# A change to a kernel

A Trainium2 kernel in raw Bass. Each change is traced through the code before it is run; then its result is given, and at the end why.

## The reference

~~~python
import numpy as np
import jax
import jax.numpy as jnp
def _softmax(x, axis=-1):
    return jax.nn.softmax(x, axis=axis)
def _gelu(x):
    return jax.nn.gelu(x, approximate=True)
def _silu(x):
    return jax.nn.silu(x)
def _sigmoid(x):
    return jax.nn.sigmoid(x)
def _layernorm(x, axis=-1, eps=1e-05):
    m = jnp.mean(x, axis=axis, keepdims=True)
    v = jnp.var(x, axis=axis, keepdims=True)
    return (x - m) / jnp.sqrt(v + eps)
def _scatter_add(tgt, idx, src, axis=0):
    return tgt.at[idx].add(src)
def _segment_sum(src, seg, n):
    return jax.ops.segment_sum(src, seg, n)
kernel_name = 'mk_vit_tower_d1_tok_img768_r4_a660a4'
def setup_inputs(seed: int=0):
    np.random.seed(seed)
    _w = jnp.asarray
    def _rec_inputs():
        import jax
        import jax.numpy as jnp
        _rk = jax.random.key(seed)
        x = -0.00016672 + 0.999947 * jax.random.normal(jax.random.fold_in(_rk, 1), (64, 3, 96, 96), jnp.float32)
        return x
    x = _rec_inputs()
    def _L0_tok_setup():
        import jax, jax.numpy as jnp
        import numpy as np
        P = 16
        EMBED_DIM = 192
        key = jax.random.key(seed)
        k1, k2 = jax.random.split(key)
        x = jax.random.normal(k1, (64, 3, 96, 96), dtype=jnp.float32)
        W = jax.random.normal(k2, (3 * P * P, EMBED_DIM), dtype=jnp.float32) * (1.0 / np.sqrt(3 * P * P))
        return {'x': x, 'W': W}
    _L0_tok_all = _L0_tok_setup()
    _L0_tok_in = {k: v for k, v in _L0_tok_all.items() if k in ('W',)}
    del _L0_tok_all
    def _L0_attn_setup():
        import jax, jax.numpy as jnp
        import numpy as np
        import math
        N_EMBED = 192
        N_HEAD = 12
        BLOCK_SIZE = 512
        B, T = (4, 512)
        key = jax.random.key(seed)
        ks = jax.random.split(key, 5)
        x = jax.random.normal(ks[0], (B, T, N_EMBED), dtype=jnp.float32)
        s = 1.0 / math.sqrt(N_EMBED)
        W_attn = jax.random.uniform(ks[1], (3 * N_EMBED, N_EMBED), minval=-s, maxval=s, dtype=jnp.float32)
        b_attn = jax.random.uniform(ks[2], (3 * N_EMBED,), minval=-s, maxval=s, dtype=jnp.float32)
        W_o = jax.random.uniform(ks[3], (N_EMBED, N_EMBED), minval=-s, maxval=s, dtype=jnp.float32)
        b_o = jax.random.uniform(ks[4], (N_EMBED,), minval=-s, maxval=s, dtype=jnp.float32)
        return {'x': x, 'W_attn': W_attn, 'b_attn': b_attn, 'W_o': W_o, 'b_o': b_o}
    _L0_attn_all = _L0_attn_setup()
    _L0_attn_in = {k: v for k, v in _L0_attn_all.items() if k in ('W_attn', 'b_attn', 'W_o', 'b_o')}
    del _L0_attn_all
    def _L0_ffn_setup():
        import jax, jax.numpy as jnp
        import numpy as np
        E, C, F, K = (8, 192, 768, 2)
        key = jax.random.key(seed)
        k0, k1, k2, k3 = jax.random.split(key, 4)
        B, T = (8, 512)
        return {'x': jax.random.normal(k0, (B, T, C), jnp.float32), 'router_w': jax.random.normal(k1, (E, C), jnp.float32) * 0.02, 'w1': jax.random.normal(k2, (E, C, F), jnp.float32) * 0.02, 'b1': jnp.zeros((E, F), jnp.float32), 'w2': jax.random.normal(k3, (E, F, C), jnp.float32) * 0.02, 'b2': jnp.zeros((E, C), jnp.float32)}
    _L0_ffn_all = _L0_ffn_setup()
    _L0_ffn_in = {k: v for k, v in _L0_ffn_all.items() if k in ('router_w', 'w1', 'b1', 'w2', 'b2')}
    del _L0_ffn_all
    return {'x': x, 'L0_tok_W': _L0_tok_in['W'], 'L0_attn_W_attn': _L0_attn_in['W_attn'], 'L0_attn_b_attn': _L0_attn_in['b_attn'], 'L0_attn_W_o': _L0_attn_in['W_o'], 'L0_attn_b_o': _L0_attn_in['b_o'], 'L0_ffn_router_w': _L0_ffn_in['router_w'], 'L0_ffn_w1': _L0_ffn_in['w1'], 'L0_ffn_b1': _L0_ffn_in['b1'], 'L0_ffn_w2': _L0_ffn_in['w2'], 'L0_ffn_b2': _L0_ffn_in['b2']}
def reference(x, L0_tok_W, L0_attn_W_attn, L0_attn_b_attn, L0_attn_W_o, L0_attn_b_o, L0_ffn_router_w, L0_ffn_w1, L0_ffn_b1, L0_ffn_w2, L0_ffn_b2):
    import jax
    import jax.numpy as jnp
    def _L0_tok_ref(x, W):
        import jax, jax.numpy as jnp
        import numpy as np
        P = 16
        EMBED_DIM = 192
        B, C, H, Wd = x.shape
        xp = x.reshape(B, C, H // P, P, Wd // P, P)
        xp = jnp.transpose(xp, (0, 2, 4, 3, 5, 1))
        xp = xp.reshape(B, H // P * (Wd // P), P * P * C)
        return jnp.einsum('bnd,de->bne', xp, W)
    def _L0_attn_ref(x, W_attn, b_attn, W_o, b_o):
        import jax, jax.numpy as jnp
        import numpy as np
        import math
        N_EMBED = 192
        N_HEAD = 12
        BLOCK_SIZE = 512
        B, T = (4, 512)
        Bsz, Tlen, C = x.shape
        hd = C // N_HEAD
        qkv = x @ W_attn.T + b_attn
        q, k, v = jnp.split(qkv, 3, axis=2)
        q = q.reshape(Bsz, Tlen, N_HEAD, hd).transpose(0, 2, 1, 3)
        k = k.reshape(Bsz, Tlen, N_HEAD, hd).transpose(0, 2, 1, 3)
        v = v.reshape(Bsz, Tlen, N_HEAD, hd).transpose(0, 2, 1, 3)
        att = jnp.einsum('bhqd,bhkd->bhqk', q, k) * (1.0 / math.sqrt(hd))
        causal = jnp.tril(jnp.ones((Tlen, Tlen), dtype=bool))
        att = jnp.where(causal[None, None], att, -jnp.inf)
        att = jax.nn.softmax(att, axis=-1)
        y = jnp.einsum('bhqk,bhkd->bhqd', att, v)
        y = y.transpose(0, 2, 1, 3).reshape(Bsz, Tlen, C)
        return y @ W_o.T + b_o
    def _L0_ffn_ref(x, router_w, w1, b1, w2, b2):
        import jax, jax.numpy as jnp
        import numpy as np
        E, C, F, K = (8, 192, 768, 2)
        B, T, Cc = x.shape
        flat = x.reshape(-1, Cc)
        logits = flat @ router_w.T
        probs = jax.nn.softmax(logits.astype(jnp.float32), axis=-1)
        top_w, top_i = jax.lax.top_k(probs, K)
        top_w = (top_w / top_w.sum(-1, keepdims=True)).astype(x.dtype)
        out = jnp.zeros_like(flat)
        for e in range(E):
            w_e = jnp.sum(top_w * (top_i == e), axis=-1)[:, None]
            h = jax.nn.gelu(flat @ w1[e] + b1[e], approximate=False)
            out = out + w_e * (h @ w2[e] + b2[e])
        return out.reshape(B, T, Cc)
    h = _L0_tok_ref(x, L0_tok_W)
    h = h + _L0_attn_ref(_layernorm(h, axis=-1), L0_attn_W_attn, L0_attn_b_attn, L0_attn_W_o, L0_attn_b_o)
    h = h + _L0_ffn_ref(_layernorm(h, axis=-1), L0_ffn_router_w, L0_ffn_w1, L0_ffn_b1, L0_ffn_w2, L0_ffn_b2)
    return h
_drawn_inputs = setup_inputs
def setup_inputs(seed=0):
    import zlib
    import numpy as np
    out = dict(_drawn_inputs(seed))
    spreads = {'L0_ffn_b1': (0.0, 0.374), 'L0_ffn_b2': (0.0, 0.1)}
    factors = {}
    for name, (base, spread) in spreads.items():
        noise = np.random.default_rng([zlib.crc32(name.encode()), seed]).standard_normal(out[name].shape)
        drawn = base * np.exp(spread * noise) if base else spread * noise
        out[name] = jnp.asarray(drawn.astype(out[name].dtype))
    for name, factor in factors.items():
        out[name] = (out[name] * factor).astype(out[name].dtype)
    return out
~~~

## The kernel

This version passes the check below. Parts that the changes do not touch are left out, as marked.

~~~python
from contextlib import ExitStack
import numpy as np
import concourse.bass as bass
from concourse import mybir
F32 = mybir.dt.float32
F16 = mybir.dt.float16
BF16 = mybir.dt.bfloat16
U32 = mybir.dt.uint32
ALU = mybir.AluOpType
ACT = mybir.ActivationFunctionType
AX = mybir.AxisListType
B, CIN, IMG, PATCH = 64, 3, 96, 16
SIDE = IMG // PATCH
T = SIDE * SIDE
C, HEADS = 192, 12
HD = C // HEADS
E, F = 8, 768
DTOK = CIN * PATCH * PATCH
KT = DTOK // 128
TI = 3
TT = TI * T
NT = -(-B // TI)
HC = C // 2
HH = HEADS // 2
GH = 3
NG = HEADS // GH
KEYS = GH * T
GC = GH * HD
VC = GC + GH
FC = F // 128
LAST = B * T - (NT - 1) * TT
TOPK = 2
ST_ = 128
NS = TOPK * B * T // ST_ + E - 1
ROW = C + 4
TOKEN, FIRST, GAP, SECOND = range(C, ROW)
DUMP = ST_
S_X, S_W = 2.0 ** 8, 2.0 ** 10
S_XW = S_X * S_W
S_Q, S_V, S_P, S_G = 2.0 ** 6, 2.0 ** 8, 2.0 ** 12, 2.0 ** 6
EPS = 1e-5
PRODUCTS = [(0, 0), (0, 1), (1, 0)]
CR = 2
def DONE(t):
    return t + 1 + CR
def FREE2(t):
    return t + 1
def ADDED(n):
    return 16 * n
def FREE1(t):
    return t + CR
def build(nc, xt, wtok, wqkv, wo, wr, w1, w2, idf, idh, selq, causal, selv, hmask, vmask, vones, eid,
          before, tileno, tokens, real, empty, slots, out):
    ds = bass.ds
    ctx = ExitStack()
    with ctx:
        def sb(name, shape, dt=F32):
            return ctx.enter_context(nc.sbuf_tensor(name, shape, dt))
        def sem(name):
            return ctx.enter_context(nc.semaphore(name))
        H = sb("H", [TT, NT * C])
        XN = sb("XN", [HC + 1, NT * 4 * TT], F16)
        W1 = [sb(f"W1{p}", [HC + 1, E * 2 * F], F16) for p in "hl"]
        W2E = FC * C + C
        W2 = [sb(f"W2{p}", [128, E * W2E], F16) for p in "hl"]
        ST = sb("ST", [TT, NT * 6])
        MEAN = sb("MEAN", [TT, NT])
        VAR = sb("VAR", [TT, NT])
        DM = sb("DM", [TT, NT])
        SCALE = sb("SCALE", [128, 1])
        RS = sb("RS", [TT, NT])
        EPSV = sb("EPSV", [TT, 1])
        ONE = sb("ONE", [1, 128], F16)
        IDF = sb("IDF", [128, 128])
        IDH = sb("IDH", [128, 128], F16)
        SELQ = sb("SELQ", [T, TT], BF16)
        CAUS = sb("CAUS", [T, T], BF16)
        SELV = sb("SELV", [TT, TI * KEYS], F16)
        HM = sb("HM", [HC, HH * TT], F16)
        VM = sb("VM", [KEYS, C])
        VO = sb("VO", [KEYS, GH], F16)
        EID = sb("EID", [TT, E])
        WA = [sb(f"WA{p}", [HC + 1, 2 * 3 * C], F16) for p in "hl"]
        WO = [sb(f"WO{p}", [HC + 1, 2 * C], F16) for p in "hl"]
        WR = [sb(f"WR{p}", [HC, 2 * E], F16) for p in "hl"]
        WSTG = sb("WSTG", [128, 2 * F])
        REG = sb("REG", [128, max(6 * KT * TT, NT * ROW)])
        XW = KT * TT
        XHL = REG[:, 4 * XW:6 * XW].bitcast(F16)
        Y = [REG[0:TT, p * NT * C // 2:(p + 1) * NT * C // 2].bitcast(F16) for p in range(2)]
        RB = REG[0:TT, 0:NT * ROW]
        RBH = RB.bitcast(F16)
        KW = 2 * HH * TT
        KBR = sb("KBR", [128, 2 * KW])
        KB = [KBR[0:HC, p * KW:(p + 1) * KW].bitcast(F16) for p in range(2)]
        WT = [KBR[:, p * KT * C // 2:(p + 1) * KT * C // 2].bitcast(F16) for p in range(2)]
        cut = [0]
        def after(cols):
            cut[0] += cols
            return KBR[:, cut[0] - cols:cut[0]]
        XR = [after(C) for _ in range(2)]
        XM = [after(ROW - C) for _ in range(2)]
        YO = [after(C) for _ in range(2)]
        IDX = [after(1).bitcast(U32) for _ in range(2)]
        MATCH = [after(1) for _ in range(2)]
        GATE = [after(1) for _ in range(2)]
        BEFORE = after(64).bitcast(F16)[0:TT]
        ONES = after(64).bitcast(F16)[0:TT]
        TILENO, TOKENS, REAL = after(NS), after(NT)[0:TT], after(1)[0:TT]
        EXPF, EXPI = after(NS), after(NS).bitcast(mybir.dt.int32)
        PASSED = after(NS * (E - 1))
        CNTI = after(E).bitcast(mybir.dt.int32)
        CUM = [after(2 * E) for _ in range(2)]
        START = after(E)
        JUNK, JUNK2 = after(1), after(1)[0:1]
        DW = TI * (TT + T)
        PTR = sb("PTR", [128, 2 * NG * DW])
        PT = [PTR[0:KEYS, p * NG * DW:(p + 1) * NG * DW].bitcast(F16) for p in range(2)]
        SMALL = [(wtok, WT, 128, KT * C), (wqkv, WA, HC + 1, 6 * C), (wo, WO, HC + 1, 2 * C), (wr, WR, HC, 2 * E)]
        RAW, at = [], 0
        for _, _, rows, cols in SMALL:
            RAW.append(PTR[0:rows, at:at + cols])
            at += cols
        G = PTR[:, 0:2 * F]
        GP = [PTR[:, (2 + p) * F:(3 + p) * F].bitcast(F16) for p in range(2)]
        XF = sb("XF", [TT, 2 * C])
        XP = sb("XP", [TT, 2 * 2 * C], F16)
        QM = [sb(f"QM{p}", [HC, 2 * 2 * DW], F16) for p in "hl"]
        KP = [sb(f"KP{p}", [HC, 2 * 2 * TT], F16) for p in "hl"]
        VP = [sb(f"VP{p}", [TT, 2 * C], F16) for p in "hl"]
        VB = [sb(f"VB{p}", [KEYS, 2 * TI * NG * VC], F16) for p in "hl"]
        LG = VB[0][:, 0:2 * NT * E].bitcast(F32)
        MX = sb("MX", [TT, 2 * HEADS])
        PR = sb("PR", [TT, 2 * HEADS * T])
        RD = sb("RD", [TT, 2 * HEADS])
        YF = sb("YF", [TT, 2 * C])
        YT = sb("YT", [HC + 1, 2 * 4 * ST_], F16)
        M8 = PR[:, 0:NT * E]
        I8 = PR[:, NT * E:2 * NT * E].bitcast(U32)
        OH = [WSTG[0:TT, n * NT * E:(n + 1) * NT * E] for n in range(2)]
        OWN = [WSTG[0:TT, (2 + n) * NT * E:(3 + n) * NT * E] for n in range(2)]
        SLOTS = WSTG[0:TT, 4 * NT * E:5 * NT * E]
        CHOSEN = WSTG[0:TT, 5 * NT * E:5 * NT * E + NT * E // 2].bitcast(F16)
        RT = PR[:, 2 * NT * E:2 * NT * E + 8 * NT]
        SLOTI = PR[:, 2 * NT * E + 8 * NT:2 * NT * E + 10 * NT].bitcast(U32)
        PSA = ctx.enter_context(nc.psum_tensor("PSA", [128, 8 * 512], F32))
        def bank(n, rows, cols, dt=F32):
            v = PSA[0:rows, n * 512:(n + 1) * 512]
            return (v.bitcast(dt) if dt != F32 else v)[:, 0:cols]
# ... lines 150 to 165 left out
        yt_mm, yt_done, op_mm, h2_done, st2_done, mv2_done = [sem(n) for n in ("yt_mm", "yt_done", "op_mm", "h2_done", "st2_done", "mv2_done")]
# ... lines 167 to 170 left out
        b2_in = sem("b2_in")
        w_in = [sem(f"w_in{n}") for n in range(2)]
        w_scaled, w_hi, w_lo = sem("w_scaled"), sem("w_hi"), sem("w_lo")
        later_in, ones_set, empty_in, h_stored = sem("later_in"), sem("ones_set"), sem("empty_in"), sem("h_stored")
        rank_mm, count, dispatched = sem("rank_mm"), sem("count"), sem("dispatched")
        rows_in = [sem(f"rows_in{n}") for n in range(2)]
        meta_in = [sem(f"meta_in{n}") for n in range(2)]
        match_done, gate_done, xr_mm, xt_done = sem("match_done"), sem("gate_done"), sem("xr_mm"), sem("xt_done")
        up_mm, gelu_done, gh_done, gl_done, down_mm, y_done = [sem(n) for n in ("up_mm", "gelu_done", "gh_done", "gl_done", "down_mm", "y_done")]
        y_added, add_turn = sem("y_added"), sem("add_turn")
        CONSTS = [(IDF, idf), (IDH, idh), (SELQ, selq), (CAUS, causal), (SELV, selv), (HM, hmask), (VM, vmask), (VO, vones), (EID, eid)]
        LATER = [(BEFORE, before), (TILENO, tileno), (TOKENS, tokens), (REAL, real)]
        ROUTED = 15
        FILLS = 12
        block = ctx.enter_context(nc.Block())
        def xs(slot, k):
            return REG[:, (2 * slot + k) * XW:(2 * slot + k + 1) * XW]
        def xhl(u, p):
            return XHL[:, (2 * u + p) * XW:(2 * u + p + 1) * XW]
        def htile(t):
            return H[:, ds(t * C, C)]
        def xn(t, p, c):
            return XN[:, ds(t * (4 * TT) + (2 * p + c) * TT, TT)]
        def diag(buf, u, n):
            return buf[:, u * n * DW:(u + 1) * n * DW].rearrange("p (b q) -> p b q", q=TT + T)[:, :, 0:T]
        def kbd(p, u):
            return KB[p][:, u * KW:(u + 1) * KW]
        def vbd(p, u):
            return VB[p][:, u * TI * NG * VC:(u + 1) * TI * NG * VC]
        def heads(ap):
            return ap.rearrange("p (h k) -> p h k", h=HEADS)
        def row_part(N, t, u, at, cols):
            return XP[:, u * 2 * C + at:u * 2 * C + at + cols] if N is N1 else RBH[:, ds(t * (2 * ROW) + at, cols)]
        PIECES = 2 * E
# ... lines 205 to 207 left out
        OP_STEPS = PIECES // 2 - W2_STEPS
        def w1_piece(work, i, u):
            at = (i * 2 + u) * F
            work(i * 2 + u, u, W1, at, WSTG[0:HC + 1, u * F:(u + 1) * F])
        def w2_piece(work, i, u):
            at = (i * 2 + u) * (W2E // 2)
            work(i * 2 + (u + PIECES), u, W2, at, WSTG[:, u * F:u * F + W2E // 2])
        @block.sync
        def _(sp):
            def patches(pair, slot):
                sp.dma_start(REG[:, slot * 2 * XW:(slot + 1) * 2 * XW].rearrange("p (t c) -> p t c", t=2),
                             xt[ds(pair * 2, 2), :, :].rearrange("t p c -> p t c")).then_inc(x_in[slot], 16)
            sp.dma_start(RAW[0], wtok).then_inc(raw_in[0], 16)
            patches(0, 0)
            patches(1, 1)
            for n in range(1, len(SMALL)):
                sp.dma_start(RAW[n], SMALL[n][0]).then_inc(raw_in[n], 16)
            for dst, src in CONSTS:
                sp.dma_start(dst[:, :], src).then_inc(const_in, 16)
            LOOPED = (NT // 2 - 3) // 2
            with sp.Fori(0, LOOPED) as i:
                for slot in range(2):
                    sp.wait_ge(xl_done, i * 4 + (2 * slot + 2 + CR))
                    patches(i * 2 + (2 + slot), slot)
            for pair in range(2 + 2 * LOOPED, NT // 2):
                sp.wait_ge(xl_done, 2 * (pair - 1) + CR)
                patches(pair, pair % 2)
            with sp.Fori(0, PIECES // 2) as i:
                for u in range(2):
                    sp.wait_ge(w_lo, i * 2 + (u + 1))
                    sp.dma_start(WSTG[0:HC + 1, u * F:(u + 1) * F], w1[:, ds((i * 2 + u) * F, F)]).then_inc(w_in[u], 16)
            with sp.Fori(0, PIECES // 2) as i:
                for u in range(2):
                    sp.wait_ge(w_lo, i * 2 + (PIECES + u + 1))
                    sp.dma_start(WSTG[:, u * F:u * F + W2E // 2], w2[:, ds((i * 2 + u) * (W2E // 2), W2E // 2)]).then_inc(w_in[u], 16)
            sp.dma_start(slots.rearrange("(n p) c -> p n c", p=ST_), empty.unsqueeze(1).to_broadcast([ST_, NS, ROW])).then_inc(empty_in, 16)
            sp.wait_ge(h2_done, DONE(NT - 1))
            sp.dma_start(out[0:(NT - 1) * TT, :].rearrange("(t p) c -> p t c", p=TT),
                         H[:, 0:(NT - 1) * C].rearrange("p (t c) -> p t c", c=C)).then_inc(h_stored, 16)
            sp.dma_start(out[(NT - 1) * TT:B * T, :], H[0:LAST, (NT - 1) * C:NT * C]).then_inc(h_stored, 16)
            sp.dma_start(out[B * T:B * T + DUMP, :], empty[:, 0:C]).then_inc(h_stored, 16)
            sp.wait_ge(s_mm, DONE(NT - 1))
            for dst, src in LATER:
                sp.dma_start(dst, src).then_inc(later_in, 16)
            sp.wait_ge(dispatched, 16 * TOPK * NT)
            sp.wait_ge(empty_in, 16)
            def load_rows(s, u, free):
                at = ds(s * ST_, ST_)
                if free:
                    sp.wait_ge(xr_mm, FREE2(s))
                sp.dma_start(XR[u], slots[at, 0:C]).then_inc(rows_in[u], 16)
                if free:
                    sp.wait_ge(gate_done, FREE2(s))
                sp.dma_start(XM[u], slots[at, C:ROW]).then_inc(meta_in[u], 16)
            load_rows(0, 0, False)
            load_rows(1, 1, False)
            with sp.Fori(0, (NS - 3) // 2) as i:
                for u in range(2):
                    load_rows(i * 2 + (2 + u), u, True)
            load_rows(NS - 1, 0, True)
            sp.wait_ge(h_stored, 48)
            sp.wait_ge(y_added, ADDED(NS))
        @block.gpsimd
        def _(gp):
            for s in (kbl_done, yl_done):
# ... lines 273 to 277 left out
            for n, (dst, value) in enumerate(fills):
                if n:
                    gp.wait_ge(consts_set, n)
                nc.gpsimd.memset(dst, value).then_inc(consts_set, 1)
            gp.wait_ge(consts_set, len(fills))
            gp.wait_ge(const_in, 16 * len(CONSTS))
            nc.gpsimd.tensor_copy(VB[0][:, :].rearrange("p (n c) -> p n c", c=VC)[:, :, GC:VC],
# ... lines 285 to 289 left out
            def piece_low(n, u, to, at, raw):
                gp.wait_ge(w_hi, n + 1)
                nc.gpsimd.tensor_tensor(to[1][0:raw.shape[0], ds(at, raw.shape[1])], raw,
                                        to[0][0:raw.shape[0], ds(at, raw.shape[1])], ALU.subtract).then_inc(w_lo, 1)
            def keys_low(t, u):
                gp.wait_ge(kl_done, DONE(t))
                gp.wait_ge(s_mm, FREE2(t))
                nc.gpsimd.tensor_tensor(
                    kbd(1, u).rearrange("p (c h k) -> p c h k", c=2, h=HH),
                    KP[1][:, u * 2 * TT:(u + 1) * 2 * TT].rearrange("p (c k) -> p c k", c=2).unsqueeze(2).to_broadcast([HC, 2, HH, TT]),
                    HM[:, :].rearrange("p (h k) -> p h k", h=HH).unsqueeze(1).to_broadcast([HC, 2, HH, TT]),
                    ALU.mult).then_inc(kbl_done, 1)
            def y_low(t, u):
                gp.wait_ge(yh_done, t + 1)
                nc.gpsimd.tensor_tensor(Y[1][:, ds(t * C, C)], YF[:, u * C:(u + 1) * C], Y[0][:, ds(t * C, C)], ALU.subtract).then_inc(yl_done, 1)
# ... lines 305 to 327 left out
            with gp.Fori(0, OP_STEPS) as i:
                for u in range(2):
                    w2_piece(piece_low, i + W2_STEPS, u)
            gp.wait_ge(s_mm, DONE(NT - 1))
            nc.gpsimd.memset(ONES, 1.0).then_inc(ones_set, 1)
            gp.wait_ge(ones_set, 1)
            nc.gpsimd.memset(CUM[0], 0.0).then_inc(ones_set, 1)
            gp.wait_ge(ones_set, 2)
            nc.gpsimd.memset(CUM[1], 0.0).then_inc(ones_set, 1)
            gp.wait_ge(empty_in, 16)
            gp.wait_ge(route, ROUTED)
            for t in range(NT):
                n = TT if t < NT - 1 else LAST
                for k in range(TOPK):
                    gp.indirect_dma_start(out=slots, out_offset=bass.IndirectOffsetOnAxis(ap=SLOTI[0:n, k * NT + t:k * NT + t + 1], axis=0),
                                          in_=RB[0:n, t * ROW:(t + 1) * ROW], in_offset=None).then_inc(dispatched, 16)
            gp.wait_ge(h_stored, 48)
            def add_rows(s, u, first=False):
                if not first:
                    gp.wait_ge(add_turn, s)
                    gp.wait_ge(y_added, ADDED(s))
                gp.wait_ge(y_done, DONE(s))
                nc.gpsimd.tensor_tensor(JUNK[0:1, :], CUM[0][0:1, 0:1], CUM[0][0:1, 0:1], ALU.add).then_inc(add_turn, 1)
                gp.indirect_dma_start(out=out, out_offset=bass.IndirectOffsetOnAxis(ap=IDX[u], axis=0),
                                      in_=YO[u], in_offset=None, compute_op=ALU.add).then_inc(y_added, 16)
            add_rows(0, 0, True)
            with gp.Fori(0, (NS - 1) // 2) as i:
                for v in (1, 2):
                    add_rows(i * 2 + v, v % 2)
        @block.scalar
        def _(act):
            for s in (xh_done, h_done, N1[1], N1[4], qh_done, kh_done, vh_done, p_done, pth_done, yt_done, N2[1], N2[4], gelu_done, gh_done):
                act.sem_inc(s, CR)
            for n, (_, parts, _, _) in enumerate(SMALL):
                act.wait_ge(raw_in[n], 16)
                nc.scalar.activation(parts[0][:, :], RAW[n], ACT.Copy, scale=S_W).then_inc(small_hi, 1)
            def patch_hi(t, u, slot, k, landed):
                act.wait_ge(x_in[slot], landed)
                act.wait_ge(emb_mm, FREE2(t))
                nc.scalar.activation(xhl(u, 0), xs(slot, k), ACT.Copy, scale=S_X).then_inc(xh_done, 1)
            def h_out(t, u):
                act.wait_ge(emb_mm, DONE(t))
                nc.scalar.activation(htile(t), bank(u, TT, C), ACT.Copy, scale=1 / S_XW).then_inc(h_done, 1)
# ... lines 371 to 379 left out
            def deviation(mv, done):
                act.wait_ge(mv, 6)
                nc.scalar.activation(RS[:, :], VAR[:, :], ACT.Sqrt, bias=EPSV[:, 0:1], scale=1 / (C * S_X ** 2)).then_inc(done, 1)
            def norm_hi(N, t, u):
                act.wait_ge(N[0], DONE(t))
                act.wait_ge(N[3], FREE2(t))
                nc.scalar.activation(row_part(N, t, u, 0, C), XF[:, u * C:(u + 1) * C], ACT.Copy).then_inc(N[1], 1)
            def norm_out(N, t, u):
                act.wait_ge(N[3], DONE(t))
                if N is N1:
                    nc.scalar.activation(XN[0:HC, ds(t * (4 * TT), 4 * TT)], bank(2 + u, HC, 4 * TT, F16), ACT.Copy).then_inc(N[4], 1)
                else:
                    act.wait_ge(r_mm, FREE2(t))
                    nc.scalar.activation(YT[0:HC, u * 4 * ST_:(u + 1) * 4 * ST_].rearrange("p (n q) -> p n q", q=ST_)[:, :, 0:TT],
                                         bank(2 + u, HC, 4 * TT, F16).rearrange("p (n q) -> p n q", q=TT), ACT.Copy).then_inc(N[4], 1)
            def piece_hi(n, u, to, at, raw):
                act.wait_ge(w_in[u], (n - u) * 8 + 16)
                nc.scalar.activation(raw, raw, ACT.Copy, scale=S_W).then_inc(w_scaled, 1)
                act.wait_ge(w_scaled, n + 1)
                nc.scalar.activation(to[0][0:raw.shape[0], ds(at, raw.shape[1])], raw, ACT.Copy).then_inc(w_hi, 1)
# ... lines 400 to 426 left out
            def exps(t, u):
                act.wait_ge(sub_done, DONE(t))
                pr = PR[:, u * HEADS * T:(u + 1) * HEADS * T]
                nc.scalar.activation(pr, pr, ACT.Exp, scale=HD ** -0.5 / S_Q ** 2).then_inc(p_done, 1)
            def y_hi(t, u):
                act.wait_ge(yf_done, DONE(t))
                nc.scalar.activation(Y[0][:, ds(t * C, C)], YF[:, u * C:(u + 1) * C], ACT.Copy).then_inc(yh_done, 1)
            def probs_hi(t, u):
                act.wait_ge(pt_mm, DONE(t))
                act.wait_ge(o_mm, FREE2(t))
                nc.scalar.activation(diag(PT[0], u, NG), bank(3, KEYS, NG * TT).rearrange("p (b q) -> p b q", q=T), ACT.Copy,
                                     scale=S_P).then_inc(pth_done, 1)
# ... lines 439 to 471 left out
            def y_out(t, u):
                    act.wait_ge(yt_mm, DONE(t))
                    act.wait_ge(op_mm, FREE2(t))
                    nc.scalar.activation(YT[0:HC, u * 4 * ST_:(u + 1) * 4 * ST_].rearrange("p (n q) -> p n q", q=ST_)[:, :, 0:TT],
                                         bank(u, HC, 4 * TT, F16).rearrange("p (n q) -> p n q", q=TT), ACT.Copy).then_inc(yt_done, 1)
# ... lines 477 to 506 left out
        def _(dve):
# ... lines 508 to 510 left out
            def low(dst, src, scale, hi):
                return nc.vector.scalar_tensor_tensor(dst, src, scale, hi, ALU.mult, ALU.subtract)
# ... lines 513 to 515 left out
            def patch_lo(t, u, slot, k):
                dve.wait_ge(xh_done, DONE(t))
                low(xhl(u, 1), xs(slot, k), S_X, xhl(u, 0)).then_inc(xl_done, 1)
            def stats(t, st):
                nc.vector.bn_stats(ST[:, ds(t * 6, 6)], htile(t)).then_inc(st, 1)
# ... lines 521 to 543 left out
            def norm_row(N, t, u):
                dve.wait_ge(N[2], FREE2(t))
                nc.vector.tensor_scalar(XF[:, u * C:(u + 1) * C], htile(t), MEAN[:, ds(t, 1)], RS[:, ds(t, 1)],
                                        ALU.subtract, ALU.mult).then_inc(N[0], 1)
            def norm_lo(N, t, u):
                dve.wait_ge(N[1], DONE(t))
                nc.vector.tensor_tensor(row_part(N, t, u, C, C), XF[:, u * C:(u + 1) * C],
                                        row_part(N, t, u, 0, C), ALU.subtract).then_inc(N[2], 1)
            def norm(N, sd, rs):
                dve.wait_ge(sd, 1)
                nc.vector.reciprocal(RS[:, :], RS[:, :]).then_inc(rs, 1)
                dve.wait_ge(rs, 1)
                norm_row(N, 0, 0)
# ... lines 557 to 579 left out
            def shift(t, u):
                dve.wait_ge(s_mm, DONE(t))
                dve.wait_ge(sub_done, FREE2(t))
                mx = MX[:, u * HEADS:(u + 1) * HEADS]
                nc.vector.tensor_reduce(mx, heads(bank(2, TT, HEADS * T)), AX.X, ALU.max).then_inc(mx_done, 1)
                dve.wait_ge(mx_done, DONE(t))
                dve.wait_ge(pt_mm, FREE2(t))
                nc.vector.tensor_tensor(heads(PR[:, u * HEADS * T:(u + 1) * HEADS * T]), heads(bank(2, TT, HEADS * T)),
                                        mx.unsqueeze(2).to_broadcast([TT, HEADS, T]), ALU.subtract).then_inc(sub_done, 1)
            def values(t, u):
                dve.wait_ge(vr_mm, DONE(t))
                dve.wait_ge(o_mm, FREE2(t))
                for p, done in ((0, vbh_done), (1, vbl_done)):
                    nc.vector.tensor_tensor(
                        vbd(p, u).rearrange("p (b g c) -> p b g c", b=TI, g=NG)[:, :, :, 0:GC],
                        PSA[0:KEYS, 4 * 512:7 * 512].rearrange("p (b c) -> p b c", b=TI)[:, :, p * C:(p + 1) * C].rearrange("p b (g c) -> p b g c", g=NG),
                        VM[:, :].rearrange("p (g c) -> p g c", g=NG).unsqueeze(1).to_broadcast([KEYS, TI, NG, GC]),
                        ALU.mult).then_inc(done, 1)
            def probs_lo(t, u):
                dve.wait_ge(pth_done, DONE(t))
                low(diag(PT[1], u, NG), bank(3, KEYS, NG * TT).rearrange("p (b q) -> p b q", q=T), S_P, diag(PT[0], u, NG)).then_inc(ptl_done, 1)
# ... lines 601 to 642 left out
            def residual(t, u):
                dve.wait_ge(op_mm, DONE(t))
                nc.vector.scalar_tensor_tensor(htile(t), bank(2 + u, TT, C), 1 / S_XW, htile(t), ALU.mult, ALU.add).then_inc(h2_done, 1)
# ... lines 646 to 659 left out
            def logits(t, u):
                dve.wait_ge(r_mm, DONE(t))
                nc.vector.tensor_copy(LG[:, ds(t * E, E)], bank(4 + u, TT, E)).then_inc(lg_done, 1)
# ... lines 663 to 698 left out
            def routed(n):
                dve.wait_ge(route, n)
# ... lines 701 to 743 left out
            for k in range(2):
                dve.wait_ge(count, 11 + k)
                nc.vector.tensor_reduce(col[6 + k], OWN[k].rearrange("p (t e) -> p t e", e=E), AX.X, ALU.add).then_inc(count, 1)
            dve.wait_ge(count, 14)
            nc.vector.tensor_copy(SLOTI, RT[:, 6 * NT:8 * NT]).then_inc(route, 1)
            nc.vector.tensor_copy(EXPI, EXPF).then_inc(count, 1)
            def rows_out(s, u):
                dve.wait_ge(xr_mm, DONE(s))
                dve.wait_ge(up_mm, FREE2(s))
                nc.vector.tensor_copy(YT[0:HC, u * 4 * ST_:(u + 1) * 4 * ST_], bank(6 + u, HC, 4 * ST_, F16)).then_inc(xt_done, 1)
            def hidden_lo(s, u):
                dve.wait_ge(gh_done, DONE(s))
                g = slice(u * F, (u + 1) * F)
                low(GP[1][:, g], G[:, g], S_G, GP[0][:, g]).then_inc(gl_done, 1)
            def gates(s, u, landed, waits=True):
                dve.wait_ge(meta_in[u], landed)
                if waits:
                    dve.wait_ge(y_added, ADDED(s - 1))
                dve.wait_ge(y_done, FREE2(s))
                nc.vector.tensor_tensor(MATCH[u], XM[u][:, 1:2], EXPF[:, ds(s, 1)], ALU.is_equal).then_inc(match_done, 1)
                nc.vector.tensor_copy(IDX[u], XM[u][:, 0:1]).then_inc(match_done, 1)
                dve.wait_ge(match_done, 2 * s + 2)
                nc.vector.scalar_tensor_tensor(GATE[u], MATCH[u], XM[u][:, 2:3], XM[u][:, 3:4], ALU.mult, ALU.add).then_inc(gate_done, 1)
            def gated(s, u):
                dve.wait_ge(down_mm, DONE(s))
                dve.wait_ge(gate_done, DONE(s))
                nc.vector.tensor_scalar(YO[u], bank(4 + u, ST_, C), GATE[u][:, 0:1], None, ALU.mult).then_inc(y_done, 1)
            dve.wait_ge(count, 15)
            rows_out(0, 0)
            gates(0, 0, 16, False)
            rows_out(1, 1)
            hidden_lo(0, 0)
            def step(s, u, landed, waits=True):
                rows_out(s + 2, u)
                hidden_lo(s + 1, 1 - u)
                gated(s, u)
                gates(s + 1, 1 - u, landed, waits)
            step(0, 0, 16, False)
            with dve.Fori(0, (NS - 3) // 2) as i:
                for v in (1, 2):
                    step(i * 2 + v, v % 2, i * 16 + 32)
            hidden_lo(NS - 1, 0)
            gated(NS - 2, 1)
            gates(NS - 1, 0, 16 * (NS // 2 + 1))
            gated(NS - 1, 0)
        @block.tensor
        def _(pe):
            for s in (emb_mm, N1[3], qk_mm, v_mm, s_mm, pt_mm, vr_mm, o_mm, yt_mm, op_mm, N2[3], r_mm, up_mm, down_mm, xr_mm):
                pe.sem_inc(s, CR)
            def embed(t, u):
                pe.wait_ge(xl_done, DONE(t))
                pe.wait_ge(h_done, FREE2(t))
                n = 0
                for k in range(KT):
                    for a, b in PRODUCTS:
                        ins = nc.tensor.matmul(bank(u, TT, C), xhl(u, a)[:, k * TT:(k + 1) * TT], WT[b][:, k * C:(k + 1) * C],
                                               start=n == 0, stop=n == 3 * KT - 1)
                        n += 1
                ins.then_inc(emb_mm, 1)
            pe.wait_ge(small_lo, 1)
            with pe.Fori(0, NT // 2) as i:
                for u in range(2):
                    embed(i * 2 + u, u)
            def norm_transpose(N, t, u):
                pe.wait_ge(N[2], DONE(t))
                pe.wait_ge(N[4], FREE2(t))
                for p in range(2):
                    for c in range(2):
                        n = 2 * p + c
                        ins = nc.tensor.transpose(bank(2 + u, HC, 4 * TT, F16)[:, n * TT:(n + 1) * TT],
                                                  row_part(N, t, u, n * HC, HC), IDH[0:TT, 0:TT])
                ins.then_inc(N[3], 1)
# ... lines 816 to 852 left out
            def transpose_probs(t, u):
                pe.wait_ge(p_done, DONE(t))
                pe.wait_ge(ptl_done, FREE1(t))
                for g in range(NG):
                    at = u * HEADS * T + g * KEYS
                    ins = nc.tensor.transpose(bank(3, KEYS, NG * TT)[:, g * TT:(g + 1) * TT], PR[:, at:at + KEYS], IDF[0:TT, 0:TT])
                ins.then_inc(pt_mm, 1)
            def spread_values(t, u):
                pe.wait_ge(vl_done, DONE(t))
                pe.wait_ge(vbl_done, FREE1(t))
                for b in range(TI):
                    for p in range(2):
                        ins = nc.tensor.matmul(bank(4 + b, KEYS, 2 * C)[:, p * C:(p + 1) * C], SELV[:, b * KEYS:(b + 1) * KEYS],
                                               VP[p][:, u * C:(u + 1) * C], start=True, stop=True)
                ins.then_inc(vr_mm, 1)
# ... lines 868 to 913 left out
            def transpose_y(t, u):
                pe.wait_ge(yl_done, DONE(t))
                pe.wait_ge(yt_done, FREE2(t))
                for p in range(2):
                    for c in range(2):
                        n = 2 * p + c
                        ins = nc.tensor.transpose(bank(u, HC, 4 * TT, F16)[:, n * TT:(n + 1) * TT], Y[p][:, ds(t * C + c * HC, HC)], IDH[0:TT, 0:TT])
                ins.then_inc(yt_mm, 1)
# ... lines 922 to 966 left out
            for t in range(NT):
                ins = nc.tensor.matmul(bank(7, ST_, E), ONES, CHOSEN[:, t * E:(t + 1) * E], start=t == 0, stop=t == NT - 1)
            ins.then_inc(rank_mm, 1)
            def transpose_rows(s, u, landed):
                pe.wait_ge(rows_in[u], landed)
                pe.wait_ge(xt_done, FREE2(s))
                x = XR[u].bitcast(F16)
                for n in range(4):
                    ins = nc.tensor.transpose(bank(6 + u, HC, 4 * ST_, F16)[:, n * ST_:(n + 1) * ST_], x[:, n * HC:(n + 1) * HC], IDH[:, :])
                ins.then_inc(xr_mm, 1)
            def up(s, u, e):
                pe.wait_ge(xt_done, DONE(s))
                pe.wait_ge(gelu_done, FREE2(s))
                for f in range(FC):
                    w = f % (FC // 2) * ST_
                    k = 0
                    for c in range(2):
                        for a, b in PRODUCTS:
                            at = u * 4 * ST_ + (2 * b + c) * ST_
                            ins = nc.tensor.matmul(bank(2 * u + f // (FC // 2), 128, FC // 2 * ST_)[:, w:w + ST_],
                                                   W1[a][:, ds(e * (2 * F) + (c * F + f * 128), 128)], YT[:, at:at + ST_], start=k == 0, stop=k == 5)
                            k += 1
                ins.then_inc(up_mm, 1)
            def down(s, u, e):
                pe.wait_ge(gl_done, DONE(s))
                pe.wait_ge(y_done, FREE2(s))
                for f in range(FC):
                    for a, b in PRODUCTS:
                        at = (u * FC + f) * ST_
                        nc.tensor.matmul(bank(4 + u, ST_, C), GP[a][:, at:at + ST_], W2[b][:, ds(e * W2E + f * C, C)],
                                         start=(f, a, b) == (0, 0, 0), stop=False)
                for p in range(2):
                    ins = nc.tensor.matmul(bank(4 + u, ST_, C), ONE[:, :], W2[p][0:1, ds(e * W2E + FC * C, C)], start=False, stop=p == 1)
                ins.then_inc(down_mm, 1)
            def experts(s, n):
                return nc.values_load_multi_w_load_instructions(EXPI[0:1, ds(s, n)], [mybir.EngineType.PE],
                                                                min_val=0, max_val=E - 1,
                                                                skip_runtime_bounds_check_because="the table counts E - 1 comparisons")[1]
# ... lines 1005 to 1023 left out
def kernel(**inputs):
# ... lines 1025 to 1027 left out
    def arr(name):
        return np.asarray(inputs[name])
    def ones_row(w, bias):
        cols = w.shape[1]
        r = np.zeros((HC + 1, 2, cols), w.dtype)
        r[0:HC] = w.reshape(2, HC, cols).transpose(1, 0, 2)
        r[HC, 1] = bias
        return r.reshape(HC + 1, 2 * cols)
# ... lines 1036 to 1046 left out
    tok = np.arange(TT)
    data = {
# ... lines 1049 to 1062 left out
        "vones": (key[:, None] // T == np.arange(GH)[None, :]).astype(np.float16),
        "before": (tok[:, None] < np.arange(128)[None, :]).astype(np.float16),
        "tileno": np.tile(np.arange(NS), (ST_, 1)).astype(np.float32),
        "tokens": (np.arange(NT)[None, :] * TT + tok[:, None]).astype(np.float32),
        "real": (tok[:, None] < LAST).astype(np.float32),
        "empty": np.concatenate([np.zeros((ST_, C)), B * T + np.arange(ST_)[:, None], -np.ones((ST_, 1)), np.zeros((ST_, 2))], 1).astype(np.float32),
        "eid": np.tile(np.arange(E), (TT, 1)).astype(np.float32),
    }
    nc = bacc.Bacc("TRN2", target_bir_lowering=False, num_devices=1)
    arrays, args = {}, []
    for name in ("eid", "before", "tileno", "tokens", "real", "empty"):
        data[name] = data.pop(name)
    for name, a in data.items():
        arrays[name] = np.ascontiguousarray(a)
        args.append(nc.dram_tensor(name, a.shape, mybir.dt.from_np(a.dtype), kind="ExternalInput").ap())
    args.append(nc.dram_tensor("slots", (NS * ST_, ROW), F32, kind="Internal").ap())
    args.append(nc.dram_tensor("out", (B * T + DUMP, C), F32, kind="ExternalOutput").ap())
    build(nc, *args)
    r = run_bass_kernel_spmd(nc, [arrays], core_ids=[0])
    return np.asarray(r.results[0]["out"])[0:B * T].reshape(B, T, C)
~~~

## The check

Each version is built for the chip and then run in the instruction-level simulator with its race detector on. The run must end, and the outputs must be finite and agree with the reference within bounds. A version can fail by a data race, a semaphore race, a deadlock, NaN or inf, wrong values, a read of memory that it has not written, or a refusal by the build. The simulator fills memory that was never written with NaN and refuses most reads of bytes that still belong to an earlier tile.

## Change 1, to the kernel above

~~~diff
--- before.py
+++ after.py
@@ -34,7 +34,7 @@
 NS = TOPK * B * T // ST_ + E - 1
 ROW = C + 4
 TOKEN, FIRST, GAP, SECOND = range(C, ROW)
-DUMP = ST_
+SPARE = NS * ST_
 S_X, S_W = 2.0 ** 8, 2.0 ** 10
 S_XW = S_X * S_W
 S_Q, S_V, S_P, S_G = 2.0 ** 6, 2.0 ** 8, 2.0 ** 12, 2.0 ** 6
@@ -45,12 +45,10 @@
     return t + 1 + CR
 def FREE2(t):
     return t + 1
-def ADDED(n):
-    return 16 * n
 def FREE1(t):
     return t + CR
 def build(nc, xt, wtok, wqkv, wo, wr, w1, w2, idf, idh, selq, causal, selv, hmask, vmask, vones, eid,
-          before, tileno, tokens, real, empty, slots, out):
+          before, tileno, tokens, real, empty, slots, yrows, out):
     ds = bass.ds
     ctx = ExitStack()
     with ctx:
@@ -123,6 +121,11 @@
             at += cols
         G = PTR[:, 0:2 * F]
         GP = [PTR[:, (2 + p) * F:(3 + p) * F].bitcast(F16) for p in range(2)]
+        BATCHES, at = [], 0
+        for tiles, home in ((6, REG[0:TT, 0:6 * 2 * C]), (6, W2[0][0:TT, 0:6 * 4 * C].bitcast(F32)),
+                            (6, W2[1][0:TT, 0:6 * 4 * C].bitcast(F32)), (4, W2[0][0:TT, 6 * 4 * C:10 * 4 * C].bitcast(F32))):
+            BATCHES.append((at, tiles, home))
+            at += tiles
         XF = sb("XF", [TT, 2 * C])
         XP = sb("XP", [TT, 2 * 2 * C], F16)
         QM = [sb(f"QM{p}", [HC, 2 * 2 * DW], F16) for p in "hl"]
@@ -171,13 +174,15 @@
         b2_in = sem("b2_in")
         w_in = [sem(f"w_in{n}") for n in range(2)]
         w_scaled, w_hi, w_lo = sem("w_scaled"), sem("w_hi"), sem("w_lo")
-        later_in, ones_set, empty_in, h_stored = sem("later_in"), sem("ones_set"), sem("empty_in"), sem("h_stored")
+        later_in, ones_set, empty_in = sem("later_in"), sem("ones_set"), sem("empty_in")
         rank_mm, count, dispatched = sem("rank_mm"), sem("count"), sem("dispatched")
         rows_in = [sem(f"rows_in{n}") for n in range(2)]
         meta_in = [sem(f"meta_in{n}") for n in range(2)]
         match_done, gate_done, xr_mm, xt_done = sem("match_done"), sem("gate_done"), sem("xr_mm"), sem("xt_done")
         up_mm, gelu_done, gh_done, gl_done, down_mm, y_done = [sem(n) for n in ("up_mm", "gelu_done", "gh_done", "gl_done", "down_mm", "y_done")]
-        y_added, add_turn = sem("y_added"), sem("add_turn")
+        store_turn = sem("store_turn")
+        y_stored = [sem(f"y_stored{u}") for u in range(2)]
+        parts_in, summed, out_stored = [sem(f"parts_in{n}") for n in range(len(BATCHES))], sem("summed"), sem("out_stored")
         CONSTS = [(IDF, idf), (IDH, idh), (SELQ, selq), (CAUS, causal), (SELV, selv), (HM, hmask), (VM, vmask), (VO, vones), (EID, eid)]
         LATER = [(BEFORE, before), (TILENO, tileno), (TOKENS, tokens), (REAL, real)]
         ROUTED = 15
@@ -240,12 +245,7 @@
                 for u in range(2):
                     sp.wait_ge(w_lo, i * 2 + (PIECES + u + 1))
                     sp.dma_start(WSTG[:, u * F:u * F + W2E // 2], w2[:, ds((i * 2 + u) * (W2E // 2), W2E // 2)]).then_inc(w_in[u], 16)
-            sp.dma_start(slots.rearrange("(n p) c -> p n c", p=ST_), empty.unsqueeze(1).to_broadcast([ST_, NS, ROW])).then_inc(empty_in, 16)
-            sp.wait_ge(h2_done, DONE(NT - 1))
-            sp.dma_start(out[0:(NT - 1) * TT, :].rearrange("(t p) c -> p t c", p=TT),
-                         H[:, 0:(NT - 1) * C].rearrange("p (t c) -> p t c", c=C)).then_inc(h_stored, 16)
-            sp.dma_start(out[(NT - 1) * TT:B * T, :], H[0:LAST, (NT - 1) * C:NT * C]).then_inc(h_stored, 16)
-            sp.dma_start(out[B * T:B * T + DUMP, :], empty[:, 0:C]).then_inc(h_stored, 16)
+            sp.dma_start(slots.rearrange("(n p) c -> p n c", p=ST_), empty.rearrange("(n p) c -> p n c", p=ST_)).then_inc(empty_in, 16)
             sp.wait_ge(s_mm, DONE(NT - 1))
             for dst, src in LATER:
                 sp.dma_start(dst, src).then_inc(later_in, 16)
@@ -265,8 +265,18 @@
                 for u in range(2):
                     load_rows(i * 2 + (2 + u), u, True)
             load_rows(NS - 1, 0, True)
-            sp.wait_ge(h_stored, 48)
-            sp.wait_ge(y_added, ADDED(NS))
+            for u in range(2):
+                sp.wait_ge(y_stored[u], 16 * ((NS + 1 - u) // 2))
+            for n, (t, tiles, home) in enumerate(BATCHES):
+                rows = yrows[t * TT * TOPK:(t + tiles) * TT * TOPK, :].rearrange("(t p k) c -> p t (k c)", p=TT, k=TOPK)
+                sp.dma_start(home.rearrange("p (t c) -> p t c", t=tiles), rows).then_inc(parts_in[n], 16)
+            for n, (t, tiles, home) in enumerate(BATCHES):
+                sp.wait_ge(summed, 2 * n + 2)
+                full = min(t + tiles, NT - 1)
+                sp.dma_start(out[t * TT:full * TT, :].rearrange("(t p) c -> p t c", p=TT),
+                             H[:, t * C:full * C].rearrange("p (t c) -> p t c", c=C)).then_inc(out_stored, 16)
+            sp.dma_start(out[(NT - 1) * TT:B * T, :], H[0:LAST, (NT - 1) * C:NT * C]).then_inc(out_stored, 16)
+            sp.wait_ge(out_stored, 16 * (len(BATCHES) + 1))
         @block.gpsimd
         def _(gp):
             for s in (kbl_done, yl_done):
@@ -341,19 +351,17 @@
                 for k in range(TOPK):
                     gp.indirect_dma_start(out=slots, out_offset=bass.IndirectOffsetOnAxis(ap=SLOTI[0:n, k * NT + t:k * NT + t + 1], axis=0),
                                           in_=RB[0:n, t * ROW:(t + 1) * ROW], in_offset=None).then_inc(dispatched, 16)
-            gp.wait_ge(h_stored, 48)
-            def add_rows(s, u, first=False):
+            def store_rows(s, u, first=False):
                 if not first:
-                    gp.wait_ge(add_turn, s)
-                    gp.wait_ge(y_added, ADDED(s))
+                    gp.wait_ge(store_turn, s)
                 gp.wait_ge(y_done, DONE(s))
-                nc.gpsimd.tensor_tensor(JUNK[0:1, :], CUM[0][0:1, 0:1], CUM[0][0:1, 0:1], ALU.add).then_inc(add_turn, 1)
-                gp.indirect_dma_start(out=out, out_offset=bass.IndirectOffsetOnAxis(ap=IDX[u], axis=0),
-                                      in_=YO[u], in_offset=None, compute_op=ALU.add).then_inc(y_added, 16)
-            add_rows(0, 0, True)
+                nc.gpsimd.tensor_tensor(JUNK[0:1, :], CUM[0][0:1, 0:1], CUM[0][0:1, 0:1], ALU.add).then_inc(store_turn, 1)
+                gp.indirect_dma_start(out=yrows, out_offset=bass.IndirectOffsetOnAxis(ap=IDX[u], axis=0),
+                                      in_=YO[u], in_offset=None).then_inc(y_stored[u], 16)
+            store_rows(0, 0, True)
             with gp.Fori(0, (NS - 1) // 2) as i:
                 for v in (1, 2):
-                    add_rows(i * 2 + v, v % 2)
+                    store_rows(i * 2 + v, v % 2)
         @block.scalar
         def _(act):
             for s in (xh_done, h_done, N1[1], N1[4], qh_done, kh_done, vh_done, p_done, pth_done, yt_done, N2[1], N2[4], gelu_done, gh_done):
@@ -755,37 +763,45 @@
                 dve.wait_ge(gh_done, DONE(s))
                 g = slice(u * F, (u + 1) * F)
                 low(GP[1][:, g], G[:, g], S_G, GP[0][:, g]).then_inc(gl_done, 1)
-            def gates(s, u, landed, waits=True):
+            def gates(s, u, landed, stored=None):
                 dve.wait_ge(meta_in[u], landed)
-                if waits:
-                    dve.wait_ge(y_added, ADDED(s - 1))
-                dve.wait_ge(y_done, FREE2(s))
+                if stored is not None:
+                    dve.wait_ge(y_stored[u], stored)
                 nc.vector.tensor_tensor(MATCH[u], XM[u][:, 1:2], EXPF[:, ds(s, 1)], ALU.is_equal).then_inc(match_done, 1)
-                nc.vector.tensor_copy(IDX[u], XM[u][:, 0:1]).then_inc(match_done, 1)
-                dve.wait_ge(match_done, 2 * s + 2)
+                dve.wait_ge(match_done, 2 * s + 1)
+                nc.vector.tensor_tensor(IDX[u], XM[u][:, 0:1], MATCH[u], ALU.subtract).then_inc(match_done, 1)
                 nc.vector.scalar_tensor_tensor(GATE[u], MATCH[u], XM[u][:, 2:3], XM[u][:, 3:4], ALU.mult, ALU.add).then_inc(gate_done, 1)
             def gated(s, u):
                 dve.wait_ge(down_mm, DONE(s))
                 dve.wait_ge(gate_done, DONE(s))
+                dve.wait_ge(match_done, 2 * s + 2)
                 nc.vector.tensor_scalar(YO[u], bank(4 + u, ST_, C), GATE[u][:, 0:1], None, ALU.mult).then_inc(y_done, 1)
             dve.wait_ge(count, 15)
             rows_out(0, 0)
-            gates(0, 0, 16, False)
+            gates(0, 0, 16)
             rows_out(1, 1)
             hidden_lo(0, 0)
-            def step(s, u, landed, waits=True):
+            def step(s, u, landed, stored=None):
                 rows_out(s + 2, u)
                 hidden_lo(s + 1, 1 - u)
                 gated(s, u)
-                gates(s + 1, 1 - u, landed, waits)
-            step(0, 0, 16, False)
+                gates(s + 1, 1 - u, landed, stored)
+            step(0, 0, 16)
             with dve.Fori(0, (NS - 3) // 2) as i:
                 for v in (1, 2):
-                    step(i * 2 + v, v % 2, i * 16 + 32)
+                    step(i * 2 + v, v % 2, i * 16 + 32, i * 16 + 16)
             hidden_lo(NS - 1, 0)
             gated(NS - 2, 1)
-            gates(NS - 1, 0, 16 * (NS // 2 + 1))
+            gates(NS - 1, 0, 16 * (NS // 2 + 1), 16 * (NS // 2))
             gated(NS - 1, 0)
+            for n, (t, tiles, home) in enumerate(BATCHES):
+                dve.wait_ge(parts_in[n], 16)
+                part = home.rearrange("p (t k c) -> p t k c", t=tiles, k=TOPK)
+                for k in range(TOPK):
+                    if k:
+                        dve.wait_ge(summed, 2 * n + 1)
+                    h = H[:, t * C:(t + tiles) * C].rearrange("p (t c) -> p t c", c=C)
+                    nc.vector.tensor_tensor(h, h, part[:, :, k, :], ALU.add).then_inc(summed, 1)
         @block.tensor
         def _(pe):
             for s in (emb_mm, N1[3], qk_mm, v_mm, s_mm, pt_mm, vr_mm, o_mm, yt_mm, op_mm, N2[3], r_mm, up_mm, down_mm, xr_mm):
@@ -974,6 +990,8 @@
                 for n in range(4):
                     ins = nc.tensor.transpose(bank(6 + u, HC, 4 * ST_, F16)[:, n * ST_:(n + 1) * ST_], x[:, n * HC:(n + 1) * HC], IDH[:, :])
                 ins.then_inc(xr_mm, 1)
+            def expert(w, e, each, at, cols):
+                return w[:, at:at + (E - 1) * each + cols][:, ds(e * each, cols)]
             def up(s, u, e):
                 pe.wait_ge(xt_done, DONE(s))
                 pe.wait_ge(gelu_done, FREE2(s))
@@ -984,7 +1002,7 @@
                         for a, b in PRODUCTS:
                             at = u * 4 * ST_ + (2 * b + c) * ST_
                             ins = nc.tensor.matmul(bank(2 * u + f // (FC // 2), 128, FC // 2 * ST_)[:, w:w + ST_],
-                                                   W1[a][:, ds(e * (2 * F) + (c * F + f * 128), 128)], YT[:, at:at + ST_], start=k == 0, stop=k == 5)
+                                                   expert(W1[a], e, 2 * F, c * F + f * 128, 128), YT[:, at:at + ST_], start=k == 0, stop=k == 5)
                             k += 1
                 ins.then_inc(up_mm, 1)
             def down(s, u, e):
@@ -993,10 +1011,10 @@
                 for f in range(FC):
                     for a, b in PRODUCTS:
                         at = (u * FC + f) * ST_
-                        nc.tensor.matmul(bank(4 + u, ST_, C), GP[a][:, at:at + ST_], W2[b][:, ds(e * W2E + f * C, C)],
+                        nc.tensor.matmul(bank(4 + u, ST_, C), GP[a][:, at:at + ST_], expert(W2[b], e, W2E, f * C, C),
                                          start=(f, a, b) == (0, 0, 0), stop=False)
                 for p in range(2):
-                    ins = nc.tensor.matmul(bank(4 + u, ST_, C), ONE[:, :], W2[p][0:1, ds(e * W2E + FC * C, C)], start=False, stop=p == 1)
+                    ins = nc.tensor.matmul(bank(4 + u, ST_, C), ONE[:, :], expert(W2[p][0:1, :], e, W2E, FC * C, C), start=False, stop=p == 1)
                 ins.then_inc(down_mm, 1)
             def experts(s, n):
                 return nc.values_load_multi_w_load_instructions(EXPI[0:1, ds(s, n)], [mybir.EngineType.PE],
@@ -1063,9 +1081,9 @@
         "vones": (key[:, None] // T == np.arange(GH)[None, :]).astype(np.float16),
         "before": (tok[:, None] < np.arange(128)[None, :]).astype(np.float16),
         "tileno": np.tile(np.arange(NS), (ST_, 1)).astype(np.float32),
-        "tokens": (np.arange(NT)[None, :] * TT + tok[:, None]).astype(np.float32),
+        "tokens": (2 * (np.arange(NT)[None, :] * TT + tok[:, None]) + 1).astype(np.float32),
         "real": (tok[:, None] < LAST).astype(np.float32),
-        "empty": np.concatenate([np.zeros((ST_, C)), B * T + np.arange(ST_)[:, None], -np.ones((ST_, 1)), np.zeros((ST_, 2))], 1).astype(np.float32),
+        "empty": np.concatenate([np.zeros((NS * ST_, C)), TOPK * B * T + np.arange(NS * ST_)[:, None], -np.ones((NS * ST_, 1)), np.zeros((NS * ST_, 2))], 1).astype(np.float32),
         "eid": np.tile(np.arange(E), (TT, 1)).astype(np.float32),
     }
     nc = bacc.Bacc("TRN2", target_bir_lowering=False, num_devices=1)
@@ -1076,7 +1094,8 @@
         arrays[name] = np.ascontiguousarray(a)
         args.append(nc.dram_tensor(name, a.shape, mybir.dt.from_np(a.dtype), kind="ExternalInput").ap())
     args.append(nc.dram_tensor("slots", (NS * ST_, ROW), F32, kind="Internal").ap())
-    args.append(nc.dram_tensor("out", (B * T + DUMP, C), F32, kind="ExternalOutput").ap())
+    args.append(nc.dram_tensor("yrows", (TOPK * B * T + SPARE, C), F32, kind="Internal").ap())
+    args.append(nc.dram_tensor("out", (B * T, C), F32, kind="ExternalOutput").ap())
     build(nc, *args)
     r = run_bass_kernel_spmd(nc, [arrays], core_ids=[0])
-    return np.asarray(r.results[0]["out"])[0:B * T].reshape(B, T, C)
+    return np.asarray(r.results[0]["out"]).reshape(B, T, C)
~~~

### Trace

1. The diff, hunk by hunk.
- `DUMP` gives way to `SPARE = NS * ST_`; `ADDED` goes; `build` gains `yrows`.
- `BATCHES` adds four landing areas, over REG, W2[0], W2[1] and W2[0] again.
- Semaphores `h_stored`, `y_added`, `add_turn` go; `store_turn`, `y_stored[2]`, `parts_in[4]`, `summed`, `out_stored` come.
- SP: `slots` is filled from a full-size `empty`, the early H stores and the `h2_done` wait go, and a tail loads `yrows` and stores H.
- Pool: `store_rows` scatters plainly into `yrows`, without accumulation.
- DVE: `gates` waits on `y_stored[u]`, IDX becomes TOKEN minus MATCH, one wait moves to `gated`, and a summing tail is added.
- PE: `expert` re-expresses the weight slices.
- Host: `tokens` becomes 2*token+1, `empty` has NS*ST_ rows, `yrows` is Internal DRAM, `out` has B*T rows.

2. Constants. T=36, TT=108, NT=22, B*T=2304, LAST=2304-2268=36, NS=36+7=43, ROW=196. `slots` has 5504 rows. `yrows` has 4608+5504=10112 rows. The batches (start, tiles) are (0,6), (6,6), (12,6), (18,4).

3. Do the homes fit? REG has max(3888, 4312)=4312 columns and 2304 are used. W2 has 8*1344=10752 fp16 columns. The second home takes 0..4608 (2304 fp32) and the fourth takes 4608..7680 (1536 fp32 = 4*384). The two in W2[0] are disjoint, so sizes close.

4. Are the homes free when loaded? SP first waits `y_stored[0]` at 16*22 and `y_stored[1]` at 16*21, which is every store (22 even tiles, 21 odd). Each store follows `y_done`, which follows `down_mm`, so PE has finished with W2. REG was the dispatch source, and SP waited for `dispatched` at 16*44. Both orders hold.

5. Indices. A real row carries 2*token+1. MATCH is 1 where FIRST equals the expert, so the two choices go to 2*token and 2*token+1. An empty row has FIRST=-1, EXPF is never negative, so MATCH=0 and its index is 4608+slot number. All indices are unique, at most 10111, and exact in fp32. The lines that put TOKENS in RB are left out; their use of it is not guessed at.

6. Counts in `gates`. Loop trip i=0, s=1: gates(2,0), landed 32, stored 16, which is store 0. s=2: gates(3,1), landed 32, stored 16, which is store 1. Middle i=10, s=21: gates(22,0), stored 176 = 11 stores of tiles 0..20. Last i=19, s=40: gates(41,1), stored 320 = 20 stores, tiles 1..39. The final gates(42,0) has landed 352 and stored 336 = 21 stores, tiles 0..40. All exact.

7. Could two stores in flight fill one `y_stored[u]`? Store s+2 needs `y_done` of s+2, whose `gated` follows `gates(s+2)`, which waited for store s to finish. One in flight per semaphore; the Trainium skill's DMA page asks for exactly that.

8. Is YO[u] or IDX[u] overwritten while being scattered? `gates(s,u)` waits for store s-2 before writing IDX[u], and `gated(s,u)` comes after it. The removed `y_done` wait also protected GATE[u] from being rewritten before `gated(s-2)` read it; store s-2 itself waited on that `y_done`, so the protection remains.

9. Can `match_done >= 2*s+1` be met by another increment? `gated(s-1)` has already waited for 2*s, so the next increment is MATCH(s). IDX(s) gives 2*s+2, awaited in `gated(s)` before Pool may read IDX. The counting is sound.

10. XM[u] is reloaded after `gate_done` only. GATE no longer waits for the IDX subtraction, which reads XM[u][:,0:1]. VectorE is a strict FIFO, and its DRAIN makes the next operation start after the pipe empties, except where an instruction is not held. The read precedes GATE's completion in queue order. This is a small residual doubt about the race detector.

11. Does losing `h2_done` expose LATER's destinations in KBR? KB's final reader is `s_mm`, and SP still waits for `s_mm` at DONE(21) first. H is now read by SP only after `summed`. No earlier H store remains to race the additions.

12. `expert`: for W1 the last base is 768+640=1408, and 1408+7*1536+128=12288, the width. For W2 the bias slice gives 1152+7*1344+192=10752, also the width. The addresses are unchanged.

13. DVE tail: k=0 and k=1 on one H range are split by `summed >= 2*n+1`. SP waits for 2*n+2 before each store. The fourth store uses full=min(22,21)=21, then the last tile's 36 rows are stored apart. Final count 16*5, correct.

14. Who writes every `yrows` row that the tail reads? The fourth load takes `yrows[18*216 : 22*216]`, rows 3888..4751. Real tokens own rows 0..4607 only. Tile 21 has 36 real tokens, so partitions 36..107 read rows 4608..4751. They lie in the spare area, where row 4608+j is written only when slot j is still empty.

15. Which slots are j=0..143? The first slots, presumably expert 0's (the START lines are partly left out). 4608 assignments over 8 experts average 576, so 0..143 are filled by real rows. A filled slot j scatters to its token's row, never to 4608+j. Even if some were empty, the slots at the start of a used tile are filled first, so row 4608 at least stays unwritten. No line initialises `yrows`, which is Internal and is not passed in.

16. Follow it on. The DMA for n=3 brings those unwritten bytes into W2[0][36:108, ...]. The addition then covers all of `H[:, 18*C:22*C]` on 108 partitions, with no limit to LAST. The simulator holds NaN in unwritten memory, so H tile 21, partitions 36..107, turns NaN. The output takes only `H[0:LAST, ...]` there, so stored values stay finite and right. The failure is the read itself, not the result.

17. Weighing. The arithmetic, slot reuse and semaphore counts hold. Step 14 is met on every schedule, at the fourth batch load and the additions after it. The check counts a read of never-written memory as a failure, with NaN on the way as its other face. A race on XM (step 10) is only a weak possibility. The forecast is failure by a read of unwritten `yrows` rows 4608..4751; the remaining chance of passing rests on the simulator tolerating a copy of bytes that never reach `out`.

Verdict before the run: it reads memory that it has not written, or goes out of bounds (chance of passing: 27 in 100).

### Result

The version produced NaN or inf.

~~~text
NonfiniteError: yrows has 27648 nan elements, 16.666666666666664%
~~~

## Trying a fix

Step 14 found it. The message's 27648 NaN elements are 144 rows of 192, its rows 4608..4751, and 16.67% is 144 of the 864 rows in the fourth load. The repair must stop loading and adding tile 21 beyond LAST partitions; dividing that batch does both.

~~~diff
--- before.py
+++ after.py
@@ -124,5 +124,6 @@
         BATCHES, at = [], 0
         for tiles, home in ((6, REG[0:TT, 0:6 * 2 * C]), (6, W2[0][0:TT, 0:6 * 4 * C].bitcast(F32)),
-                            (6, W2[1][0:TT, 0:6 * 4 * C].bitcast(F32)), (4, W2[0][0:TT, 6 * 4 * C:10 * 4 * C].bitcast(F32))):
+                            (6, W2[1][0:TT, 0:6 * 4 * C].bitcast(F32)), (3, W2[0][0:TT, 6 * 4 * C:9 * 4 * C].bitcast(F32)),
+                            (1, W2[0][0:LAST, 9 * 4 * C:10 * 4 * C].bitcast(F32))):
             BATCHES.append((at, tiles, home))
             at += tiles
@@ -269,13 +270,13 @@
                 sp.wait_ge(y_stored[u], 16 * ((NS + 1 - u) // 2))
             for n, (t, tiles, home) in enumerate(BATCHES):
-                rows = yrows[t * TT * TOPK:(t + tiles) * TT * TOPK, :].rearrange("(t p k) c -> p t (k c)", p=TT, k=TOPK)
+                used = home.shape[0]
+                rows = yrows[t * TT * TOPK:(t * TT + tiles * used) * TOPK, :].rearrange("(t p k) c -> p t (k c)", p=used, k=TOPK)
                 sp.dma_start(home.rearrange("p (t c) -> p t c", t=tiles), rows).then_inc(parts_in[n], 16)
             for n, (t, tiles, home) in enumerate(BATCHES):
                 sp.wait_ge(summed, 2 * n + 2)
-                full = min(t + tiles, NT - 1)
-                sp.dma_start(out[t * TT:full * TT, :].rearrange("(t p) c -> p t c", p=TT),
-                             H[:, t * C:full * C].rearrange("p (t c) -> p t c", c=C)).then_inc(out_stored, 16)
-            sp.dma_start(out[(NT - 1) * TT:B * T, :], H[0:LAST, (NT - 1) * C:NT * C]).then_inc(out_stored, 16)
-            sp.wait_ge(out_stored, 16 * (len(BATCHES) + 1))
+                used = home.shape[0]
+                sp.dma_start(out[t * TT:t * TT + tiles * used, :].rearrange("(t p) c -> p t c", p=used),
+                             H[0:used, t * C:(t + tiles) * C].rearrange("p (t c) -> p t c", c=C)).then_inc(out_stored, 16)
+            sp.wait_ge(out_stored, 16 * len(BATCHES))
         @block.gpsimd
         def _(gp):
@@ -801,5 +802,5 @@
                     if k:
                         dve.wait_ge(summed, 2 * n + 1)
-                    h = H[:, t * C:(t + tiles) * C].rearrange("p (t c) -> p t c", c=C)
+                    h = H[0:home.shape[0], t * C:(t + tiles) * C].rearrange("p (t c) -> p t c", c=C)
                     nc.vector.tensor_tensor(h, h, part[:, :, k, :], ALU.add).then_inc(summed, 1)
         @block.tensor
~~~

The five batches cover 6, 6, 6, 3 and 1 tiles, and the last load ends at row 4608, so every loaded row belongs to a real token. The additions skip partitions 36..107 of tile 21. The homes stay disjoint, five stores complete `out_stored` at 80, and `parts_in` gains one semaphore. Remaining risks are the patterns with one tile, a semaphore limit, and a race or wrong value that the early stop hid. Chance of passing: 86 in 100.

The patched version passed the check.

The pass confirms that no unwritten row is read any more and that the patterns with one tile build; it was not run on a chip. The patch cures the fault for the check and keeps the change's plan, giving up only the single fourth load, now two loads and two more additions. The limits on load, sum and store were not tested apart. The repair did not have to take this form: by the code, writing rows 4608..4751 of `yrows` before the fourth load would also leave no unwritten row to read (not run). "its rows 4608..4751" are step 14's numbers; the message gives none.

## Why change 1 failed

The deciding rule comes from the check: memory never written reads as NaN, and the run fails by reading it, whatever reaches `out`. Before the change no scratch rows were unwritten when read: `slots` was filled whole from `empty`, and the accumulating scatter waited for `h_stored` at 48, so all of `out`, its `DUMP` rows included, had been written.

By the code, a chip's `out` would be unharmed (not run): the unwritten rows lie inside `yrows`, reach only partitions 36 to 107 of tile 21, and `H[0:LAST, (NT - 1) * C:NT * C]` never stores them. The Trainium skill's VectorE page describes the partitions as independent lanes.

On a chip. Only the checker objects to this; by the code and the pages no harm to the result on a chip follows (not run).

The trace in hindsight. The forecast was right, and step 14 decided it. Step 15 rested on left-out routing lines and a guess ("presumably expert 0's"); the message's count confirms that none of the 144 rows had been written. Step 16's account of the additions was likely not reached, since the message names `yrows`, the source of the load; its finding that the stored values stay right was not run on its own. Step 17's doubt about the simulator tolerating the copy is settled: it does not. Step 10's doubt about `XM` concerns lines that stand in the patched version too, and no race was reported there.

To carry over. When a change reads back a scratch DRAM tensor in whole tiles, compare the last tile's row range with the rows that the scatter really writes. Then either keep the load, and what uses it, to the written rows, or write the other rows first.
